# A change to a kernel

A Trainium2 kernel in raw Bass. Each change is traced through the code before it is run; then its result is given, and at the end why.

## The inputs

From the reference program:

~~~python
kernel_name = 'mk_sandwich_d1_jaxref_r2_46a774'
_drawn_inputs = setup_inputs
def setup_inputs(seed: int=0):
    np.random.seed(seed)
    _w = jnp.asarray
    def _L0_attn_setup():
        import jax, jax.numpy as jnp
        import numpy as np
        from jax import lax
        B, T, D, H = (4, 2048, 512, 16)
        d = D // H
        key = jax.random.key(seed)
        k0, k1, k2, k3, k4 = jax.random.split(key, 5)
        s = 1.0 / np.sqrt(D)
        x = jax.random.normal(k0, (B, T, D), dtype=jnp.float32)
        Wv = jax.random.normal(k1, (D, D), dtype=jnp.float32) * s
        Wo = jax.random.normal(k2, (D, D), dtype=jnp.float32) * s
        Wg = jax.random.normal(k3, (H, D), dtype=jnp.float32) * s
        Wb = jax.random.normal(k4, (H, D), dtype=jnp.float32) * s
        return {'x': x, 'Wv': Wv, 'Wo': Wo, 'Wg': Wg, 'Wb': Wb}
    _L0_attn_in = _L0_attn_setup()
    def _L0_ffn_setup():
        import jax, jax.numpy as jnp
        import numpy as np
        LN_EPS = 0.001
        EPS = 1e-05
        QB = 128.0
        def ste_round(x):
            return x + jax.lax.stop_gradient(jnp.round(x) - x)
        key = jax.random.key(seed)
        k1, k2 = jax.random.split(key)
        x = jax.random.normal(k1, (4, 4096, 512), dtype=jnp.float32)
        weight = jax.random.normal(k2, (512, 512), dtype=jnp.float32) * 0.02
        ln_gamma = jnp.ones((512,), dtype=jnp.float32)
        ln_beta = jnp.zeros((512,), dtype=jnp.float32)
        return {'x': x, 'weight': weight, 'ln_gamma': ln_gamma, 'ln_beta': ln_beta}
    _L0_ffn_in = _L0_ffn_setup()
    _d = {'L0_attn_x': _L0_attn_in['x'], 'L0_attn_Wv': _L0_attn_in['Wv'], 'L0_attn_Wo': _L0_attn_in['Wo'], 'L0_attn_Wg': _L0_attn_in['Wg'], 'L0_attn_Wb': _L0_attn_in['Wb'], 'L0_ffn_weight': _L0_ffn_in['weight'], 'L0_ffn_ln_gamma': _L0_ffn_in['ln_gamma'], 'L0_ffn_ln_beta': _L0_ffn_in['ln_beta']}
    _x0 = _d['L0_attn_x']
    _d['L0_attn_x'] = jax.random.normal(jax.random.fold_in(jax.random.key(seed), 1), (4, 4096, 512), dtype=_x0.dtype)
    del _x0
    return _d
def setup_inputs(seed=0):
    import zlib
    import numpy as np
    out = dict(_drawn_inputs(seed))
    spreads = {'L0_ffn_ln_gamma': (1.0, 0.2), 'L0_ffn_ln_beta': (0.0, 0.1)}
    factors = {}
    for name, (base, spread) in spreads.items():
        noise = np.random.default_rng([zlib.crc32(name.encode()), seed]).standard_normal(out[name].shape)
        drawn = base * np.exp(spread * noise) if base else spread * noise
        out[name] = jnp.asarray(drawn.astype(out[name].dtype))
    for name, factor in factors.items():
        out[name] = (out[name] * factor).astype(out[name].dtype)
    return out
~~~

## The kernel

This version passes the check below. Parts that the changes do not touch are left out, as marked.

~~~python
from contextlib import ExitStack
import concourse.bass as bass
from concourse import mybir
ALU = mybir.AluOpType
ACT = mybir.ActivationFunctionType
AX_X = mybir.AxisListType.X
F32 = mybir.dt.float32
F16 = mybir.dt.float16
I32 = mybir.dt.int32
RMAX = bass.bass_isa.ReduceOp.max
RADD = bass.bass_isa.ReduceOp.add
P = 128
B, T, D, H = 4, 4096, 512, 16
HD = D // H
C = P // B
KB = D // P
HB = P // HD
NT = T // C
BODY = 8
HALF = C // 2
LN_EPS = 1e-5
FFN_LN_EPS = 1e-3
QB, Q_EPS = 128.0, 1e-5
NORM2_MIN = 1e-24
LN_SHIFT = 40
G = 4
NG = NT // G
PARTS3 = ((0, 0), (0, 1), (1, 0))
def setup(nc, io, k):
    with ExitStack() as ctx:
        def sb(name, shape, dt=F32):
            return ctx.enter_context(nc.sbuf_tensor(name, shape, dt))
        def sem(name):
            return ctx.enter_context(nc.semaphore(name))
# ... lines 35 to 51 left out
        banks = [ctx.enter_context(nc.psum_tensor(f"sbank{i}", [P, D], F32)) for i in range(2)]
# ... lines 53 to 62 left out
        def _(sp):
            for n, src in (("v", io["Wv"]), ("o", io["Wo"]), ("f", io["Wf"])):
                sp.dma_start(raw[n][:, :, :], src.rearrange("(k p) n -> p k n", p=P)).then_inc(loaded[n], 16)
            sp.dma_start(raw_g[0:H, :], io["Wb"]).then_inc(loaded["g"], 16)
            sp.dma_start(raw_g[H:2 * H, :], io["Wg"]).then_inc(loaded["g"], 16)
            sp.dma_start(gb_rows[0:KB, :], io["gamma"].rearrange("(k p) -> k p", p=P)).then_inc(loaded["rows"], 16)
            sp.dma_start(gb_rows[KB:2 * KB, :], io["beta"].rearrange("(k p) -> k p", p=P)).then_inc(loaded["rows"], 16)
            for dst, src in ((k["gamma_bc"], io["gamma"]), (k["beta_bc"], io["beta"])):
                sp.dma_start(dst[:, :], src.rearrange("(a n) -> a n", a=1).to_broadcast([P, D])).then_inc(loaded["bc"], 16)
            sp.wait_ge(loaded["bc"], 32)
        @block.gpsimd
# ... lines 74 to 118 left out
        def _(act):
# ... lines 120 to 128 left out
            act.wait_ge(turned, len(turns) + 2)
            nc.scalar.activation(k["gb_cols"][:, :], banks[1][:, 0:2 * KB], ACT.Copy).then_inc(rows_s, 1)
            act.wait_ge(rows_s, 1)
        @block.vector
# ... lines 133 to 185 left out
LAG_LOAD = 12
LAG_STATS = 11
LAG_VAR = 10
LAG_XHAT = 9
LAG_TURN = 9
LAG_NORM = 8
LAG_V = 7
LAG_GRAM = 6
LAG_OUT = -1
LAG_Y = -2
LAG_RES = -3
LAG_STATS2 = -4
LAG_Z = -5
LAG_MAX = -6
FIRST, LAST = -LAG_LOAD, NT - 1 - LAG_MAX
def attention(nc, io, k):
    with ExitStack() as ctx:
        def sb(name, shape, dt=F32):
            return ctx.enter_context(nc.sbuf_tensor(name, shape, dt))
        def bank(name):
            return ctx.enter_context(nc.psum_tensor(name, [P, D], F32))
        def sem(name):
            return ctx.enter_context(nc.semaphore(name))
        x_in = sb("x_in", [P, 4, D])
        x_res = sb("x_res", [P, 4, D])
        ln_sum = sb("ln_sum", [P, 2])
        ln_mean = sb("ln_mean", [P, 4, 2])
        ln_var = sb("ln_var", [P, 2])
        ln_sc = sb("ln_sc", [P, 2, 4])
        unread = {(n, m): sb(f"unread_{n}_{m}", [P, D]) for n, m in (("ln", "sum"), ("ln", "var"), ("y", "var"), ("z", "var"))}
        x_hat = sb("x_hat", [P, 4, D])
        x_sq = sb("x_sq", [P, 2, D])
        xt = sb("xt", [P, 4, 2, KB, P], F16)
        ss = sb("ss", [P, 2, H])
        ss_raw = sb("ss_raw", [P, H])
        ss_ln = sb("ss_ln", [P, H])
        rn0 = sb("rn0", [P, 2, H])
        rn_t = sb("rn_t", [P, 2, H])
        rn = sb("rn", [P, 2, H])
        val = sb("val", [P, 8, D])
        g_exp = sb("g_exp", [P, 2, 2 * H])
        g_den = sb("g_den", [P, 2 * H])
        gates = sb("gates", [P, 8, 2 * H])
        gate = sb("gate", [P, 8, H])
        key = sb("key", [P, 2, D])
        key_t = sb("key_t", [P, 8, H, C])
        kt = sb("kt", [P, 2, KB, P])
        kbd = sb("kbd", [P, 2, HB, KB, P])
        key_b = sb("key_b", [P, 8, D])
        b_mask = sb("b_mask", [P, 2, C, H])
        m_t = sb("m_t", [P, C, 2, H])
        sys = sb("sys", [P, 2, C, C])
        t_t = sb("t_t", [P, 2, C, 2, H])
        rhs = sb("rhs", [P, 2, D])
        err = sb("err", [P, 2, D])
        state = sb("state", [P, 2, D])
        pred = sb("pred", [P, D])
        o_g = sb("o_g", [P, 2, D])
        ot = sb("ot", [P, 2, 2, KB, P], F16)
        y_var = sb("y_var", [P, 2])
        y_sc = sb("y_sc", [P, 2, 4])
        x1 = sb("x1", [P, 4, D])
        z_sum = sb("z_sum", [P, 2])
        z_mean = sb("z_mean", [P, 4, 2])
        z_var = sb("z_var", [P, 2])
        z_sc = sb("z_sc", [P, 2, 5])
        z = sb("z", [P, 2, D])
        ps_elim = [bank(f"ps_elim{i}") for i in range(2)]
        ps_ot, ps_v = bank("ps_ot"), bank("ps_v")
        ps_gram, ps_chain, ps_s, ps_y = bank("ps_gram"), bank("ps_chain"), bank("ps_s"), bank("ps_y")
        ps_xt = ps_gram
        ps_g = ps_v
        MULT = 2 * P
        x_loaded = [sem(f"x_loaded{i}") for i in range(4)]
        res_loaded = [sem(f"res_loaded{i}") for i in range(4)]
        x1_stored = [sem(f"x1_stored{i}") for i in range(4)]
        kbd_loaded = [sem(f"kbd_loaded{i}") for i in range(2)]
        gate_done = [sem(f"gate_done{i}") for i in range(8)]
        elim_mult = [sem(f"elim_mult{i}") for i in range(2)]
        elim_prod = [sem(f"elim_prod{i}") for i in range(2)]
        elim_done = [sem(f"elim_done{i}") for i in range(2)]
        names = """first_gate ln_sums ln_mean ln_var ln_veps ln_rstd ln_scale xhat_done sq_done xt_psum xt_hi xt_lo
            ss_sum ss_done ln_done rn0_done rn_sq rn_half rn_done v_psum g_psum v_done gexp_done gden_done gates_done gate_moved
            key_done keyt_done kt_psum kt_done kbd_zero keyb_done bmask_done gram_psum mt_done
            sys_done diag_done tt_done
            pred_psum rhs_done err_psum err_done s_psum state_done
            pred_done o_done ot_psum ot_hi ot_lo y_psum
            y_var y_veps y_rstd x1_done
            z_mean z_var z_gain z_veps z_rstd z_scale z_done z_kept
            max_done min_done""".split()
        s = {n: sem(n) for n in names}
        def spread(a):
            return a.unsqueeze(2).to_broadcast([P, H, HD])
        def heads(a):
            return a.rearrange("p (h e) -> p h e", h=H)
        def on(base, step, lag):
            n = times(base, BODY, step + lag)
            return n, (step + lag) % BODY, not isinstance(n, int) or 0 <= n < NT
        def upto(count):
            return min(count, NT) if isinstance(count, int) else count
        def times(base, many, more):
            return more if base is None else base * many + more
        def wait(eng, semaphore, count):
            if not isinstance(count, int) or count > 0:
                eng.wait_ge(semaphore, count)
        def quads(base, step, lag):
            return times(base, BODY // 4, (step + lag) // 4)
        def halves(base, step, lag):
            return times(base, BODY // 2, (step + lag) // 2)
        def eights(base, step, lag):
            return times(base, BODY // 8, (step + lag) // 8)
        def run(eng, step):
            turns = (NT - LAG_LOAD) // BODY
            for j in range(FIRST, BODY):
                step(None, j)
            with eng.Fori(1, turns) as base:
                for i in range(BODY):
                    step(base, i)
            for j in range(turns * BODY, LAST + 1):
                step(None, j)
        def later(l, part):
            def at(ring):
                return xt[:, ring % 4, part, :, :].rearrange("p k (b t) -> p k b t", b=B)
            return (at(l + 3)[:, :, :, C - 1:C], at(l)[:, :, :, 0:C - 1],
                    ps_xt[:, :].rearrange("p (k b t) -> p k b t", k=KB, b=B))
        block = ctx.enter_context(nc.Block())
        def rows(t, base, step, lag):
            return t[:, bass.ds(times(base, BODY * C, (step + lag) * C), C), :]
        def tile(t, ring):
            return t[:, ring, :]
        @block.sync
        def _(sp):
            def step(base, j):
                n, l, live = on(base, j, LAG_LOAD)
                if live:
# ... lines 321 to 323 left out
                    sp.dma_start(tile(x_in, l % 4), rows(io["x"], base, j, LAG_LOAD)).then_inc(x_loaded[l % 4], 16)
                n, l, live = on(base, j, LAG_GRAM)
                if live:
                    wait(sp, s["gates_done"], n + 1)
# ... lines 328 to 333 left out
                if live:
                    if isinstance(n, int) and n == 0:
                        sp.wait_ge(s["kbd_zero"], 1)
                    wait(sp, s["kt_done"], n + 1)
                    for i in range(HB):
                        sp.dma_start(kbd[HD * i:HD * i + HD, l % 2, i, :, :],
# ... lines 340 to 353 left out
        def _(pool):
            pool.memset(state[:, 0, :], 0.0).then_inc(s["state_done"], 1)
            pool.memset(kbd[:, :, :, :, :], 0.0).then_inc(s["kbd_zero"], 1)
            pool.memset(gates[:, BODY - 1, :], 0.0).then_inc(s["first_gate"], 1)
            def step(base, j):
                n, l, live = on(base, j, LAG_XHAT)
                if live:
                    wait(pool, s["ln_var"], n + 1)
                    wait(pool, s["sq_done"], n - 1)
                    sc = ln_sc[:, l % 2, :]
                    pool.tensor_tensor(sc[:, 2:3], ln_var[:, l % 2:l % 2 + 1], k["ln_eps"][:, :], ALU.add).then_inc(s["ln_veps"], 1)
                    wait(pool, s["ln_veps"], n + 1)
                    pool.tensor_tensor(sc[:, 0:1], sc[:, 2:3], k["neg_half"][:, :], ALU.pow).then_inc(s["ln_rstd"], 1)
                    wait(pool, s["ln_rstd"], n + 1)
                    pool.tensor_tensor(sc[:, 1:2], ln_mean[:, l % 4, 0:1], sc[:, 0:1], ALU.mult).then_inc(s["ln_scale"], 1)
                n, l, live = on(base, j, LAG_STATS2)
                if live:
                    wait(pool, s["x1_done"], n + 1)
                    wait(pool, s["z_var"], n - 3)
                    pool.tensor_tensor(z_mean[:, l % 4, :], z_sum[:, l % 2:l % 2 + 1].to_broadcast([P, 2]), k["mean_scales"][:, :],
                                       ALU.mult).then_inc(s["z_mean"], 1)
                n, l, live = on(base, j, LAG_STATS)
                if live:
                    wait(pool, s["ln_sums"], n + 1)
                    wait(pool, s["ln_var"], n - 3)
                    pool.tensor_tensor(ln_mean[:, l % 4, :], ln_sum[:, l % 2:l % 2 + 1].to_broadcast([P, 2]), k["mean_scales"][:, :],
                                       ALU.mult).then_inc(s["ln_mean"], 1)
                n, l, live = on(base, j, LAG_V)
                if live:
                    wait(pool, s["rn_done"], n + 1)
                    wait(pool, s["keyt_done"], n - 1)
                    wait(pool, s["kt_psum"], n - 1)
                    wait(pool, s["keyb_done"], n - 1)
                    pool.tensor_tensor(heads(key[:, l % 2, :]), heads(x_hat[:, l % 4, :]), spread(rn[:, l % 2, :]),
                                       ALU.mult).then_inc(s["key_done"], 1)
                n, l, live = on(base, j, LAG_GRAM)
                if live:
                    wait(pool, s["gates_done"], n + 1)
                    wait(pool, s["mt_done"], n - 1)
                    wait(pool, s["s_psum"], n - 7)
                    beta = gates[:, l, 0:H]
                    pool.tensor_tensor(b_mask[:, l % 2, :, :], beta.unsqueeze(1).to_broadcast([P, C, H]),
                                       k["neg_mask"][:, :].unsqueeze(2).to_broadcast([P, C, H]), ALU.mult).then_inc(s["bmask_done"], 1)
                    pool.tensor_tensor(heads(key_b[:, l, :]), heads(key[:, l % 2, :]), spread(beta),
                                       ALU.mult).then_inc(s["keyb_done"], 1)
                n, l, live = on(base, j, LAG_RES)
                if live:
                    wait(pool, s["y_var"], n + 1)
                    wait(pool, s["x1_done"], n - 1)
                    sc = y_sc[:, l % 2, :]
                    pool.tensor_tensor(sc[:, 2:3], y_var[:, l % 2:l % 2 + 1], k["attn_eps"][:, :], ALU.add).then_inc(s["y_veps"], 1)
                    wait(pool, s["y_veps"], n + 1)
                    pool.tensor_tensor(sc[:, 0:1], sc[:, 2:3], k["neg_half"][:, :], ALU.pow).then_inc(s["y_rstd"], 1)
                n, l, live = on(base, j, LAG_Z)
                if live:
                    wait(pool, s["z_var"], n + 1)
                    wait(pool, s["z_done"], n - 1)
                    sc = z_sc[:, l % 2, :]
                    pool.tensor_tensor(sc[:, 2:3], z_var[:, l % 2:l % 2 + 1], k["z_gain"][:, :], ALU.mult).then_inc(s["z_gain"], 1)
                    wait(pool, s["z_gain"], n + 1)
                    pool.tensor_tensor(sc[:, 3:4], sc[:, 2:3], k["z_eps"][:, :], ALU.add).then_inc(s["z_veps"], 1)
                    wait(pool, s["z_veps"], n + 1)
                    pool.tensor_tensor(sc[:, 0:1], sc[:, 3:4], k["neg_half"][:, :], ALU.pow).then_inc(s["z_rstd"], 1)
                    wait(pool, s["z_rstd"], n + 1)
                    pool.tensor_tensor(sc[:, 1:2], z_mean[:, l % 4, 0:1], sc[:, 0:1], ALU.mult).then_inc(s["z_scale"], 1)
                    wait(pool, s["z_scale"], n + 1)
                    pool.tensor_copy(k["z_scale"][:, bass.ds(n * 2, 2)], sc[:, 0:2]).then_inc(s["z_kept"], 1)
                n, l, live = on(base, j, 0)
                if live:
                    wait(pool, s["pred_done"], n + 1)
                    wait(pool, s["ot_psum"], n - 1)
                    wait(pool, gate_done[l], eights(base, j, 0) * 16 + 16)
                    pool.tensor_tensor(heads(o_g[:, l % 2, :]), heads(pred[:, :]), spread(gate[:, l, :]),
                                       ALU.mult).then_inc(s["o_done"], 1)
            run(pool, step)
        @block.scalar
        def _(act):
            def step(base, j):
                n, l, live = on(base, j, LAG_STATS)
                if live:
                    act.wait_ge(x_loaded[l % 4], quads(base, j, LAG_STATS) * 16 + 16)
                    wait(act, s["ln_sums"], n)
                    wait(act, s["ln_mean"], n - 1)
                    nc.scalar.activation(unread["ln", "sum"][:, :], x_in[:, l % 4, :], ACT.Copy,
                                         accum_out=ln_sum[:, l % 2:l % 2 + 1]).then_inc(s["ln_sums"], 1)
                n, l, live = on(base, j, LAG_RES)
                if live:
                    wait(act, s["y_psum"], n + 1)
                    wait(act, s["y_var"], n)
                    wait(act, s["y_veps"], n - 1)
                    nc.scalar.activation(unread["y", "var"][:, :], ps_y[:, :], ACT.Square, scale=D ** -0.5,
                                         accum_out=y_var[:, l % 2:l % 2 + 1]).then_inc(s["y_var"], 1)
                n, l, live = on(base, j, LAG_STATS2)
                if live:
                    wait(act, s["z_var"], n)
                    wait(act, s["z_mean"], n + 1)
                    wait(act, s["z_gain"], n - 1)
                    nc.scalar.activation(unread["z", "var"][:, :], x1[:, l % 4, :], ACT.Square, scale=D ** -0.5, bias=z_mean[:, l % 4, 1:2],
                                         accum_out=z_var[:, l % 2:l % 2 + 1]).then_inc(s["z_var"], 1)
                n, l, live = on(base, j, LAG_VAR)
                if live:
                    wait(act, s["ln_var"], n)
                    wait(act, s["ln_mean"], n + 1)
                    wait(act, s["ln_veps"], n - 1)
                    nc.scalar.activation(unread["ln", "var"][:, :], x_in[:, l % 4, :], ACT.Square, scale=D ** -0.5, bias=ln_mean[:, l % 4, 1:2],
                                         accum_out=ln_var[:, l % 2:l % 2 + 1]).then_inc(s["ln_var"], 1)
                n, l, live = on(base, j, LAG_XHAT)
                if live:
                    wait(act, s["ln_scale"], n + 1)
                    act.wait_ge(x_loaded[l % 4], quads(base, j, LAG_XHAT) * 16 + 16)
                    wait(act, s["xt_psum"], n - 3)
                    wait(act, s["key_done"], n - 3)
                    sc = ln_sc[:, l % 2, :]
                    nc.scalar.activation(x_hat[:, l % 4, :], x_in[:, l % 4, :], ACT.Identity,
                                         scale=sc[:, 0:1], bias=sc[:, 1:2]).then_inc(s["xhat_done"], 1)
                    wait(act, s["ss_sum"], n - 1)
                    nc.scalar.activation(x_sq[:, l % 2, :], x_in[:, l % 4, :], ACT.Square,
                                         scale=sc[:, 0:1], bias=sc[:, 1:2]).then_inc(s["sq_done"], 1)
                n, l, live = on(base, j, LAG_NORM)
                if live:
                    wait(act, s["ss_done"], n + 1)
                    wait(act, s["rn0_done"], n)
                    nc.scalar.activation(ss_ln[:, :], ss[:, l % 2, :], ACT.Ln, scale=float(2 ** LN_SHIFT)).then_inc(s["ln_done"], 1)
                    wait(act, s["ln_done"], n + 1)
                    wait(act, s["rn_done"], n - 1)
                    nc.scalar.activation(rn0[:, l % 2, :], ss_ln[:, :], ACT.Exp, scale=-0.5,
                                         bias=k["rn_bias"][:, 0:1]).then_inc(s["rn0_done"], 1)
                n, l, live = on(base, j, LAG_Z)
                if live:
                    wait(act, s["z_scale"], n + 1)
                    wait(act, s["max_done"], n)
                    wait(act, s["min_done"], n)
                    wait(act, s["x1_done"], n + 1)
                    sc = z_sc[:, l % 2, :]
                    nc.scalar.activation(z[:, l % 2, :], x1[:, l % 4, :], ACT.Identity,
                                         scale=sc[:, 0:1], bias=sc[:, 1:2]).then_inc(s["z_done"], 1)
                n, l, live = on(base, j, LAG_V)
                if live:
                    wait(act, s["v_psum"], n + 1)
                    wait(act, s["o_done"], n - 7)
                    wait(act, s["rhs_done"], n - 7)
                    nc.scalar.activation(val[:, l, :], ps_v[:, :], ACT.Copy).then_inc(s["v_done"], 1)
                n, l, live = on(base, j, 0)
                if live:
                    wait(act, s["err_psum"], n + 1)
                    wait(act, s["s_psum"], n - 1)
                    nc.scalar.activation(err[:, l % 2, :], ps_chain[:, :], ACT.Copy).then_inc(s["err_done"], 1)
                n, l, live = on(base, j, LAG_OUT)
                if live:
                    wait(act, s["ot_psum"], n + 1)
                    wait(act, s["y_psum"], n - 1)
                    nc.scalar.activation(ot[:, l % 2, 0, :, :].rearrange("p k t -> p (k t)"), ps_ot[:, :],
                                         ACT.Copy).then_inc(s["ot_hi"], 1)
                n, l, live = on(base, j, LAG_TURN)
                if live:
                    wait(act, s["xt_psum"], n + 1)
                    wait(act, s["g_psum"], n - 3)
                    last, most, src = later(l, 0)
                    nc.scalar.activation(last, src[:, :, :, 0:1], ACT.Copy)
                    nc.scalar.activation(most, src[:, :, :, 1:C], ACT.Copy).then_inc(s["xt_hi"], 1)
                n, l, live = on(base, j, LAG_V)
                if live:
                    wait(act, s["g_psum"], n + 1)
                    wait(act, s["gden_done"], n - 1)
                    nc.scalar.activation(g_exp[:, l % 2, :], ps_g[:, 0:2 * H], ACT.Exp,
                                         scale=k["gate_unit"][:, 0:1]).then_inc(s["gexp_done"], 1)
                n, l, live = on(base, j, 0)
                if live:
                    wait(act, s["s_psum"], n + 1)
                    wait(act, s["pred_psum"], n)
                    nc.scalar.activation(state[:, (l + 1) % 2, :], ps_s[:, :], ACT.Copy).then_inc(s["state_done"], 1)
                n, l, live = on(base, j, LAG_V)
                if live:
                    wait(act, s["kt_psum"], n + 1)
                    wait(act, s["gram_psum"], n - 1)
                    nc.scalar.activation(kt[:, l % 2, :, :].rearrange("p k t -> p (k t)"), ps_v[:, :],
                                         ACT.Copy).then_inc(s["kt_done"], 1)
            nc.scalar.preload_act_table_set("natural_log_exp_and_others")
            run(act, step)
        @block.vector
        def _(dve):
            def pair(base, j, ahead):
                q = j // 2 + ahead
                return times(base, BODY // 2, q), base is not None or 0 <= q < NT // 2, q % 2, times(base, BODY // 4, q // 2)
            def systems(base, j):
                q, live, r, _ = pair(base, j, 2)
                if live and j % 2 == 0:
                    wait(dve, s["mt_done"], q * 2 + 2)
                    wait(dve, s["tt_done"], q - 1)
                    dve.transpose(sys[:, r, :, :], m_t[:, :, :, :].rearrange("p i a h -> p i (a h)")).then_inc(s["sys_done"], 1)
            def diagonal(base, j):
                q, live, r, _ = pair(base, j, 2)
                if live and j % 2 == 0:
                    dve.wait_ge(s["sys_done"], q + 1)
                    flat = sys[:, r, :, :].rearrange("p i k -> p (i k)")
                    dve.memset(flat[:, 0:C * C:C + 1], 1.0).then_inc(s["diag_done"], 1)
            def columns(j):
                return (1, 8) if j % 2 == 0 else (8, HALF)
            def factors(r, c, lo, hi):
                return ps_elim[r][:, MULT:MULT + (C - 1 - lo) * (hi - lo)].rearrange("p (i k) -> p i k", k=hi - lo)
            def multipliers(base, j):
                lo, hi = columns(j)
                for (q, live, r, before), lo, hi in ((pair(base, j, 1), lo + HALF - 1, hi + HALF - 1), (pair(base, j, 2), lo, hi)):
                    if not live:
                        continue
                    if lo == 1:
                        dve.wait_ge(s["diag_done"], q + 1)
                    else:
                        dve.wait_ge(elim_prod[r], before * (C - 2) + (lo - 1))
                    dve.tensor_copy(factors(r, lo, lo, hi), sys[:, r, lo + 1:C, lo:hi]).then_inc(elim_mult[r], 1)
            def solve(base, j, part):
                lo, hi = columns(j)
                mine = range(lo + (hi - lo) * part // 3, lo + (hi - lo) * (part + 1) // 3)
                for c in mine:
                    old = (pair(base, j, 1), c + HALF - 1, lo + HALF - 1, hi + HALF - 1)
                    young = (pair(base, j, 2), c, lo, hi)
                    for (q, live, r, before), c, first, end in (old, young):
# ... lines 571 to 577 left out
                        if c > 1:
                            dve.wait_ge(elim_done[r], before * (C - 2) + (c - 1))
                        dve.tensor_tensor(tmp, factors(r, c, first, end)[:, c - first:C - 1 - first, c - first:c - first + 1].to_broadcast(shape),
                                          sys[:, r, c:c + 1, 0:c].to_broadcast(shape), ALU.mult).then_inc(elim_prod[r], 1)
                    for (q, live, r, before), c, first, end in (old, young):
                        if not live:
# ... lines 584 to 588 left out
            def solved(base, j):
                q, live, r, before = pair(base, j, 1)
                if live and j % 2 == 1:
                    dve.wait_ge(elim_done[r], before * (C - 2) + (C - 2))
                    wait(dve, s["err_psum"], q * 2 - 2)
                    dve.transpose(t_t[:, r, :, :, :].rearrange("p i a h -> p i (a h)"), sys[:, r, :, :]).then_inc(s["tt_done"], 1)
            dve.memset(k["z_ends"][:, 0, :], -3.0e38).then_inc(s["max_done"], 1)
            dve.memset(k["z_ends"][:, 1, :], 3.0e38).then_inc(s["min_done"], 1)
            def step(base, j):
# ... lines 598 to 600 left out
                    wait(dve, s["v_done"], n + 1)
                    wait(dve, s["err_psum"], n - 1)
                    dve.tensor_tensor(rhs[:, l % 2, :], val[:, l, :], ps_chain[:, :], ALU.subtract).then_inc(s["rhs_done"], 1)
                systems(base, j)
                diagonal(base, j)
                multipliers(base, j)
                solve(base, j, 0)
                n, l, live = on(base, j, LAG_NORM)
                y, t = rn0[:, l % 2, :], rn_t[:, :, :]
                if live:
                    wait(dve, s["rn0_done"], n + 1)
                    wait(dve, s["rn_half"], n)
                    dve.tensor_tensor(t[:, 0, :], y, y, ALU.mult).then_inc(s["rn_sq"], 1)
                m, k_l, k_live = on(base, j, LAG_TURN)
                if k_live:
                    wait(dve, s["sq_done"], m + 1)
                    wait(dve, s["ss_done"], m)
                    dve.tensor_reduce(ss_raw[:, :], heads(x_sq[:, k_l % 2, :]), AX_X, ALU.add).then_inc(s["ss_sum"], 1)
                if live:
                    wait(dve, s["rn_sq"], n + 1)
                    wait(dve, s["rn_done"], n)
                    dve.scalar_tensor_tensor(out=t[:, 1, :], in0=t[:, 0, :], scalar=-0.5, in1=ss[:, l % 2, :],
                                             op0=ALU.mult, op1=ALU.mult).then_inc(s["rn_half"], 1)
                if k_live:
                    wait(dve, s["ss_sum"], m + 1)
                    wait(dve, s["ln_done"], m - 1)
                    wait(dve, s["rn_half"], m - 1)
                    dve.tensor_scalar(ss[:, k_l % 2, :], ss_raw[:, :], NORM2_MIN, None, ALU.max).then_inc(s["ss_done"], 1)
                if live:
                    wait(dve, s["rn_half"], n + 1)
                    wait(dve, s["key_done"], n - 1)
                    dve.scalar_tensor_tensor(out=rn[:, l % 2, :], in0=t[:, 1, :], scalar=1.5, in1=y,
                                             op0=ALU.add, op1=ALU.mult).then_inc(s["rn_done"], 1)
                m, m_l, m_live = on(base, j, LAG_GRAM)
                if m_live:
                    wait(dve, s["gram_psum"], m + 1)
                    wait(dve, s["bmask_done"], m + 1)
                    wait(dve, s["sys_done"], times(base, BODY // 2, (j + LAG_GRAM) // 2))
                    dve.tensor_tensor(m_t[:, :, m_l % 2, :], ps_gram[:, :].rearrange("p (i h) -> p i h", h=H),
                                      b_mask[:, m_l % 2, :, :], ALU.mult).then_inc(s["mt_done"], 1)
                n, l, live = on(base, j, LAG_RES)
                if live:
                    wait(dve, s["z_done"], n - 3)
                    if not isinstance(n, int) or n >= 4:
                        dve.wait_ge(x1_stored[l % 4], quads(base, j, LAG_RES) * 16)
                    dve.wait_ge(res_loaded[l % 4], quads(base, j, LAG_RES) * 16 + 16)
                    wait(dve, s["y_rstd"], n + 1)
                    wait(dve, s["z_mean"], n - 1)
                    dve.scalar_tensor_tensor(out=x1[:, l % 4, :], in0=ps_y[:, :], scalar=y_sc[:, l % 2, 0:1], in1=x_res[:, l % 4, :],
                                             op0=ALU.mult, op1=ALU.add, accum_out=z_sum[:, l % 2:l % 2 + 1]).then_inc(s["x1_done"], 1)
                solve(base, j, 1)
                n, l, live = on(base, j, LAG_MAX)
                if live:
                    wait(dve, s["z_done"], n + 1)
                    dve.wait_ge(s["max_done"], n + 1)
                    dve.tensor_tensor(k["z_ends"][:, 0, :], z[:, l % 2, :], k["z_ends"][:, 0, :], ALU.max).then_inc(s["max_done"], 1)
                    dve.wait_ge(s["min_done"], n + 1)
                    dve.tensor_tensor(k["z_ends"][:, 1, :], z[:, l % 2, :], k["z_ends"][:, 1, :], ALU.min).then_inc(s["min_done"], 1)
                o, o_l, o_live = on(base, j, LAG_OUT)
                if o_live:
                    wait(dve, s["ot_hi"], o + 1)
                    wait(dve, s["y_psum"], o - 1)
                    dve.tensor_tensor(ot[:, o_l % 2, 1, :, :].rearrange("p k t -> p (k t)"), ps_ot[:, :],
                                      ot[:, o_l % 2, 0, :, :].rearrange("p k t -> p (k t)"), ALU.subtract).then_inc(s["ot_lo"], 1)
                n, l, live = on(base, j, 0)
                if live:
                    wait(dve, s["err_done"], n + 1)
                    wait(dve, s["o_done"], n)
                    dve.tensor_tensor(pred[:, :], val[:, l, :], ps_chain[:, :], ALU.subtract).then_inc(s["pred_done"], 1)
                n, l, live = on(base, j, LAG_TURN)
                if live:
                    wait(dve, s["xt_hi"], n + 1)
                    wait(dve, s["g_psum"], n - 3)
# ... lines 674 to 677 left out
                if live:
                    wait(dve, s["key_done"], n + 1)
                    wait(dve, s["pred_psum"], n - 7)
                    wait(dve, s["gram_psum"], n - 7)
                    dve.transpose(key_t[:, l, :, :], heads(key[:, l % 2, :])).then_inc(s["keyt_done"], 1)
                n, l, live = on(base, j, LAG_V)
                if live:
# ... lines 685 to 687 left out
                if live:
                    wait(dve, s["gden_done"], n + 1)
                    wait(dve, gate_done[(l + 1) % 8], eights(base, j, LAG_V + 1) * 16)
                    wait(dve, s["keyb_done"], n - 7)
                    wait(dve, s["o_done"], n - 7)
                    dve.reciprocal(gates[:, l, :], g_den[:, :]).then_inc(s["gates_done"], 1)
# ... lines 694 to 697 left out
        def _(pe):
            def blocks():
                for h in range(H):
                    for b in range(B):
                        yield h, slice(C * b, C * b + C), slice(HD * h, HD * h + HD)
            def chain_ready(base, j):
                n, l, live = on(base, j, 0)
                if live:
                    wait(pe, s["pred_done"], n)
                    wait(pe, s["state_done"], n + 1)
                    wait(pe, s["keyt_done"], n + 1)
            def error_ready(base, j):
                n, l, live = on(base, j, 0)
                if live:
                    wait(pe, s["tt_done"], times(base, BODY // 2, j // 2 + 1))
                    wait(pe, s["rhs_done"], n + 1)
            def gram_ready(base, j):
                n, l, live = on(base, j, LAG_GRAM)
                if live:
                    wait(pe, s["xt_lo"], upto(times(base, BODY, j + LAG_TURN)))
                    wait(pe, kbd_loaded[l % 2], halves(base, j, LAG_GRAM) * (16 * HB) + 16 * HB)
            def update_ready(base, j):
                n, l, live = on(base, j, 0)
                if live:
                    wait(pe, s["keyb_done"], n + 1)
                    wait(pe, s["err_done"], n + 1)
            def project(out, lhs, weights, steps):
                for i in steps:
                    kb, (a, w) = i // 3, PARTS3[i % 3]
                    last = pe.matmul(out, lhs[:, a, kb, :], weights[:, w, kb, :], start=(i == 0), stop=(i == 3 * KB - 1))
                return last
            WHOLE = 3 * KB
            PART = WHOLE // 2
            def step(base, j):
# ... lines 732 to 739 left out
                if v_live:
                    wait(pe, s["kt_done"], v)
                    wait(pe, s["xt_lo"], upto(v + 2))
                    project(ps_v[:, :], xt[:, v_l % 4], k["wv"], range(PART - 1))
                gram_ready(base, j)
                if v_live:
                    project(ps_v[:, :], xt[:, v_l % 4], k["wv"], range(PART - 1, PART))
                n, l, live = on(base, j, LAG_GRAM)
                if live:
                    for g in range(KB):
                        for b in range(B):
                            q = slice(C * b, C * b + C)
                            out = ps_gram[q, :].rearrange("p (i h) -> p h i", h=H)[:, HB * g:HB * g + HB, :]
                            last = pe.matmul(out, kt[:, l % 2, g, q], kbd[:, l % 2, :, g, q], start=True, stop=True)
                    last.then_inc(s["gram_psum"], 1)
                if v_live:
                    project(ps_v[:, :], xt[:, v_l % 4], k["wv"], range(PART, WHOLE - 1))
                error_ready(base, j)
                if v_live:
                    project(ps_v[:, :], xt[:, v_l % 4], k["wv"], range(WHOLE - 1, WHOLE)).then_inc(s["v_psum"], 1)
                n, l, live = on(base, j, 0)
                if live:
                    for h, q, e in blocks():
                        last = pe.matmul(ps_chain[q, e], t_t[q, l // 2 % 2, :, l % 2, h], rhs[q, l % 2, e], start=True, stop=True)
                    last.then_inc(s["err_psum"], 1)
                n, l, live = on(base, j, LAG_OUT)
                if live:
                    wait(pe, s["ot_lo"], n)
                    wait(pe, s["o_done"], n + 1)
                    for kb in range(KB):
                        last = pe.transpose(ps_ot[:, P * kb:P * kb + P], o_g[:, l % 2, P * kb:P * kb + P], k["ident"][:, :])
                    last.then_inc(s["ot_psum"], 1)
                n, l, live = on(base, j, LAG_TURN)
                if live:
                    wait(pe, s["mt_done"], upto(times(base, BODY, j + LAG_GRAM + 1)))
                    if not on(base, j, LAG_GRAM)[2]:
                        wait(pe, s["xt_lo"], n)
                    wait(pe, s["xhat_done"], n + 1)
                    for kb in range(KB):
                        last = pe.transpose(ps_xt[:, P * kb:P * kb + P], x_hat[:, l % 4, P * kb:P * kb + P], k["ident"][:, :])
                    last.then_inc(s["xt_psum"], 1)
                if v_live:
                    wait(pe, s["v_done"], v + 1)
                    project(ps_g[:, 0:2 * H], xt[:, v_l % 4], k["wgb"], range(WHOLE)).then_inc(s["g_psum"], 1)
                y, y_l, y_live = on(base, j, LAG_Y)
                if y_live:
                    wait(pe, s["x1_done"], y)
                    wait(pe, s["ot_lo"], y + 1)
                    project(ps_y[:, :], ot[:, y_l % 2], k["wo"], range(PART - 1))
                update_ready(base, j)
                if y_live:
                    project(ps_y[:, :], ot[:, y_l % 2], k["wo"], range(PART - 1, PART))
                n, l, live = on(base, j, 0)
                if live:
                    for h, q, e in blocks():
                        last = pe.matmul(ps_s[q, e], key_b[q, l, e], err[q, l % 2, e],
                                         start=(isinstance(n, int) and n == 0 and h == 0), stop=True, skip_group_check=True)
                    last.then_inc(s["s_psum"], 1)
                if v_live:
                    wait(pe, s["key_done"], v + 1)
                    wait(pe, s["gexp_done"], v + 1)
                    for kb in range(KB):
                        last = pe.transpose(ps_v[:, P * kb:P * kb + P], key[:, v_l % 2, P * kb:P * kb + P], k["ident"][:, :])
                    last.then_inc(s["kt_psum"], 1)
                if y_live:
                    project(ps_y[:, :], ot[:, y_l % 2], k["wo"], range(PART, WHOLE - 1))
                    chain_ready(base, j + 1)
                    project(ps_y[:, :], ot[:, y_l % 2], k["wo"], range(WHOLE - 1, WHOLE)).then_inc(s["y_psum"], 1)
            run(pe, step)
FLAG_LOAD = 5
FLAG_Z = 3
FLAG_T = 2
FLAG_CLIP = 1
FBODY = 8
def feed_forward(nc, io, k):
    with ExitStack() as ctx:
        def sb(name, shape, dt=F32):
            return ctx.enter_context(nc.sbuf_tensor(name, shape, dt))
        def sem(name):
            return ctx.enter_context(nc.semaphore(name))
# ... lines 820 to 843 left out
        ps_z = [ctx.enter_context(nc.psum_tensor(f"ps_z{i}", [P, G * P], F32)) for i in range(KB)]
        ps_f = [ctx.enter_context(nc.psum_tensor(f"ps_f{i}", [P, D], F32)) for i in range(G)]
# ... lines 846 to 850 left out
        def run(eng, step):
            for j in range(-FLAG_LOAD, FBODY):
                step(None, j)
            with eng.Fori(1, NG // FBODY - 1) as base:
                for i in range(FBODY):
                    step(base, i)
            for j in range(NG - FBODY, NG + 1):
                step(None, j)
        def on(base, step, lag):
            g = step + lag if base is None else base * FBODY + (step + lag)
            return g, (step + lag) % FBODY, not isinstance(g, int) or 0 <= g < NG
        def wait(eng, semaphore, count):
            if not isinstance(count, int) or count > 0:
                eng.wait_ge(semaphore, count)
# ... lines 865 to 867 left out
            def step(base, j):
                g, r, live = on(base, j, FLAG_LOAD)
                if live:
                    wait(sp, s["f_res"], (g - (FBODY - 1)) * G)
                    sp.dma_start(x1[:, r, :, :], k["x1_dram"][bass.ds(g * G, G), :, :].rearrange("g p d -> p g d"))\
                      .then_inc(loaded[r], 16)
                g, r, live = on(base, j, -1)
                if live:
                    sp.wait_ge(s["f_res"], g * G + G)
                    for b in range(B):
                        dst = io["out"][b, bass.ds(g * G * C, G * C), :].rearrange("(g t) d -> t g d", g=G)
                        sp.dma_start(dst, res[C * b:C * b + C, r % 2, :, :]).then_inc(stored[r % 2], 16)
# ... lines 880 to 883 left out
        def _(pool):
# ... lines 885 to 887 left out
            def half(base, j, lag, q):
# ... lines 889 to 891 left out
                pair = slice(2 * q, 2 * q + 2)
                eps = y_eps[:, 0:1].to_broadcast([P, 2])
                pool.wait_ge(s["f_stats"], g * G + (2 * q + 2))
                wait(pool, s["f_yn"], (g - 1) * G)
                pool.tensor_tensor(veps[:, q, :], mv[:, r % 2, pair, 1], eps, ALU.add).then_inc(s["f_veps"], 1)
                pool.tensor_tensor(neg[:, q, :], mv[:, r % 2, pair, 0], k["minus_one"][:, 0:1].to_broadcast([P, 2]),
                                   ALU.mult).then_inc(s["f_veps"], 1)
                pool.wait_ge(s["f_veps"], g * 4 + (2 * q + 2))
                pool.tensor_tensor(ysc[:, r % 2, pair, 0], veps[:, q, :], k["neg_half"][:, 0:1].to_broadcast([P, 2]),
                                   ALU.pow).then_inc(s["f_rstd"], 1)
                pool.wait_ge(s["f_rstd"], g * 2 + (q + 1))
# ... lines 903 to 908 left out
            def step(base, j):
                half(base, j, -1, 1)
                half(base, j, 0, 0)
            run(pool, step)
        @block.scalar
        def _(act):
            act.wait_ge(s["f_gb"], 1)
            def inputs(base, j, blocks):
                g, r, live = on(base, j, FLAG_T)
                for kb in blocks if live else ():
                    act.wait_ge(s["f_zt"], g * KB + (kb + 1))
                    if kb == 0:
                        wait(act, s["f_clip"], g)
                    nc.scalar.activation(u[:, kb, :], ps_z[kb][:, :], ACT.Identity, scale=gb[:, kb:kb + 1],
                                         bias=gb[:, KB + kb:KB + kb + 1]).then_inc(s["f_u"], 1)
            def outputs(base, j, lag, q):
                g, r, live = on(base, j, lag)
                for i in (2 * q, 2 * q + 1) if live else ():
                    if i == 2 * q:
                        act.wait_ge(s["f_ysc"], g * 2 + (q + 1))
                    wait(act, s["f_res"], (g - 1) * G + (i + 1))
                    nc.scalar.activation(yn[:, i, :], ps_f[i][:, :], ACT.Identity, scale=ysc[:, r % 2, i, 0:1],
                                         bias=ysc[:, r % 2, i, 1:2]).then_inc(s["f_yn"], 1)
            def step(base, j):
                outputs(base, j, -1, 1)
                g, r, live = on(base, j, FLAG_CLIP)
                if live:
                    act.wait_ge(s["f_clip"], g + 1)
                    wait(act, s["f_y"], (g - 1) * G)
                    nc.scalar.activation(xq[:, r % 2, 0, :, :], uc[:, :, :], ACT.Copy).then_inc(s["f_hi"], 1)
                inputs(base, j, (0, 1))
                outputs(base, j, 0, 0)
                inputs(base, j, (2, 3))
            run(act, step)
        @block.vector
        def _(dve):
            both = [P, 2, D]
            dve.tensor_tensor(ends_g[:, :, :], k["z_ends"][:, :, :], k["gamma_bc"][:, :].unsqueeze(1).to_broadcast(both),
                              ALU.mult).then_inc(s["f_ends_g"], 1)
            dve.wait_ge(s["f_ends_g"], 1)
            dve.tensor_tensor(ends[:, :, :], ends_g[:, :, :], k["beta_bc"][:, :].unsqueeze(1).to_broadcast(both),
                              ALU.add).then_inc(s["f_ends"], 1)
            dve.wait_ge(s["f_ends"], 1)
# ... lines 952 to 966 left out
            def sums(base, j, lag, i):
                g, r, live = on(base, j, lag)
                if live:
                    dve.wait_ge(s["f_y"], g * G + (i + 1))
                    wait(dve, s["f_ysc"], g * 2 - 2)
                    wait(dve, s["f_stats"], (g - 1) * G + (i + 1))
                    dve.bn_stats(raw[:, i, :], ps_f[i][:, :]).then_inc(s["f_sums"], 1)
            def summed(base, j, lag, i):
                g, r, live = on(base, j, lag)
                if live:
                    dve.wait_ge(s["f_sums"], g * G + (i + 1))
            def stats(base, j, lag, i):
                g, r, live = on(base, j, lag)
                if live:
                    dve.bn_aggr(mv[:, r % 2, i, :], raw[:, i, :]).then_inc(s["f_stats"], 1)
            def norm(base, j, tiles):
                g, r, live = on(base, j, FLAG_Z)
                for i in tiles if live else ():
                    if i == 0:
                        dve.wait_ge(loaded[r], (g - r) * (16 // FBODY) + 16)
                        wait(dve, s["f_zt"], (g - 1) * KB)
                        dve.wait_ge(s["f_sc"], g + 1)
                    dve.tensor_scalar(z[:, r % 2, i, :], x1[:, r, i, :], sc[:, r % 2, i, 0:1], sc[:, r % 2, i, 1:2],
                                      ALU.mult, ALU.add).then_inc(s["f_z"], 1)
# ... lines 991 to 1021 left out
            def turn(base, j, kb):
                g, r, live = on(base, j, FLAG_T)
                if live:
                    if kb == 0:
                        pe.wait_ge(s["f_z"], g * G + G)
                    wait(pe, s["f_u"], (g - 1) * KB + (kb + 1))
                    for i in range(G):
                        last = pe.transpose(ps_z[kb][:, P * i:P * i + P], z[:, r % 2, i, P * kb:P * kb + P], k["ident"][:, :])
                    last.then_inc(s["f_zt"], 1)
# ... lines 1031 to 1044 left out
def build(nc, x, Wv, Wo, Wg, Wb, Wf, gamma, beta, out):
    io = dict(x=x, Wv=Wv, Wo=Wo, Wg=Wg, Wb=Wb, Wf=Wf, gamma=gamma, beta=beta, out=out)
    with ExitStack() as ctx:
        def sb(name, shape, dt=F32):
            return ctx.enter_context(nc.sbuf_tensor(name, shape, dt))
        k = dict(
# ... lines 1051 to 1059 left out
            x1_dram=nc.dram_tensor("x1_scratch", (NT, P, D), F32).ap(),
# ... lines 1061 to 1064 left out
_INS = ["L0_attn_x", "L0_attn_Wv", "L0_attn_Wo", "L0_attn_Wg", "L0_attn_Wb", "L0_ffn_weight", "L0_ffn_ln_gamma", "L0_ffn_ln_beta"]
def kernel(**inputs):
# ... lines 1067 to 1072 left out
    for name in _INS:
        a = _np.ascontiguousarray(inputs[name])
        arrays[f"in_{name}"] = a
        args.append(nc.dram_tensor(f"in_{name}", a.shape, _mybir.dt.from_np(a.dtype), kind="ExternalInput").ap())
    out = nc.dram_tensor("out_0", (B, T, D), F32, kind="ExternalOutput").ap()
# ... lines 1078 to 1081 left out
~~~

## The check

Each version is built for the chip and then run in the instruction-level simulator with its race detector on. The run must end, and the outputs must be finite and agree with the reference within bounds. A version can fail by a data race, a semaphore race, a deadlock, NaN or inf, wrong values, a read of memory that it has not written, or a refusal by the build. The simulator fills memory that was never written with NaN and refuses most reads of bytes that still belong to an earlier tile. The race detector takes semaphore waits and drains, with what follows from them, as order. Queue order serves between TensorE's matmuls and transposes, except in the row-tile case below; on another engine it does not order a compute instruction's write after an earlier compute instruction's read, whatever the distance. It also counts as data races, when nothing orders them, two engines on one PSUM bank and 32-partition quadrant, reads included; two matmuls from different row tiles of one tiling mode into one bank and quadrant; and two Pool instructions in which different Q7 cores both read or both write the same 16 partitions, the cores being counted from each operand's start partition. A wait on an engine's compute instruction covers its earlier compute instructions. Most reads of SBUF or PSUM bytes last written under another tensor's name are refused, padding included.

## Change 1, to the kernel above

~~~diff
--- before.py
+++ after.py
@@ -232,7 +232,8 @@
         kt = sb("kt", [P, 2, KB, P])
         kbd = sb("kbd", [P, 2, HB, KB, P])
         key_b = sb("key_b", [P, 8, D])
-        b_mask = sb("b_mask", [P, 2, C, H])
+        b_mask = sb("b_mask", [P, C, H])
+        gram = sb("gram", [P, C, H])
         m_t = sb("m_t", [P, C, 2, H])
         sys = sb("sys", [P, 2, C, C])
         t_t = sb("t_t", [P, 2, C, 2, H])
@@ -266,7 +267,7 @@
         elim_done = [sem(f"elim_done{i}") for i in range(2)]
         names = """first_gate ln_sums ln_mean ln_var ln_veps ln_rstd ln_scale xhat_done sq_done xt_psum xt_hi xt_lo
             ss_sum ss_done ln_done rn0_done rn_sq rn_half rn_done v_psum g_psum v_done gexp_done gden_done gates_done gate_moved
-            key_done keyt_done kt_psum kt_done kbd_zero keyb_done bmask_done gram_psum mt_done
+            key_done keyt_done kt_psum kt_done kbd_zero keyb_done bmask_done gram_psum gram_done mt_done
             sys_done diag_done tt_done
             pred_psum rhs_done err_psum err_done s_psum state_done
             pred_done o_done ot_psum ot_hi ot_lo y_psum
@@ -389,10 +390,10 @@
                 n, l, live = on(base, j, LAG_GRAM)
                 if live:
                     wait(pool, s["gates_done"], n + 1)
-                    wait(pool, s["mt_done"], n - 1)
+                    wait(pool, s["mt_done"], n)
                     wait(pool, s["s_psum"], n - 7)
                     beta = gates[:, l, 0:H]
-                    pool.tensor_tensor(b_mask[:, l % 2, :, :], beta.unsqueeze(1).to_broadcast([P, C, H]),
+                    pool.tensor_tensor(b_mask[:, :, :], beta.unsqueeze(1).to_broadcast([P, C, H]),
                                        k["neg_mask"][:, :].unsqueeze(2).to_broadcast([P, C, H]), ALU.mult).then_inc(s["bmask_done"], 1)
                     pool.tensor_tensor(heads(key_b[:, l, :]), heads(key[:, l % 2, :]), spread(beta),
                                        ALU.mult).then_inc(s["keyb_done"], 1)
@@ -418,6 +419,12 @@
                     pool.tensor_tensor(sc[:, 1:2], z_mean[:, l % 4, 0:1], sc[:, 0:1], ALU.mult).then_inc(s["z_scale"], 1)
                     wait(pool, s["z_scale"], n + 1)
                     pool.tensor_copy(k["z_scale"][:, bass.ds(n * 2, 2)], sc[:, 0:2]).then_inc(s["z_kept"], 1)
+                n, l, live = on(base, j, LAG_GRAM)
+                if live:
+                    wait(pool, s["gram_done"], n + 1)
+                    wait(pool, s["bmask_done"], n + 1)
+                    wait(pool, s["sys_done"], times(base, BODY // 2, (j + LAG_GRAM) // 2))
+                    pool.tensor_tensor(m_t[:, :, l % 2, :], gram[:, :, :], b_mask[:, :, :], ALU.mult).then_inc(s["mt_done"], 1)
                 n, l, live = on(base, j, 0)
                 if live:
                     wait(pool, s["pred_done"], n + 1)
@@ -487,6 +494,11 @@
                     sc = z_sc[:, l % 2, :]
                     nc.scalar.activation(z[:, l % 2, :], x1[:, l % 4, :], ACT.Identity,
                                          scale=sc[:, 0:1], bias=sc[:, 1:2]).then_inc(s["z_done"], 1)
+                n, l, live = on(base, j, LAG_GRAM)
+                if live:
+                    wait(act, s["gram_psum"], n + 1)
+                    wait(act, s["mt_done"], n)
+                    nc.scalar.activation(gram[:, :, :].rearrange("p i h -> p (i h)"), ps_gram[:, :], ACT.Copy).then_inc(s["gram_done"], 1)
                 n, l, live = on(base, j, LAG_V)
                 if live:
                     wait(act, s["v_psum"], n + 1)
@@ -631,13 +643,6 @@
                     wait(dve, s["key_done"], n - 1)
                     dve.scalar_tensor_tensor(out=rn[:, l % 2, :], in0=t[:, 1, :], scalar=1.5, in1=y,
                                              op0=ALU.add, op1=ALU.mult).then_inc(s["rn_done"], 1)
-                m, m_l, m_live = on(base, j, LAG_GRAM)
-                if m_live:
-                    wait(dve, s["gram_psum"], m + 1)
-                    wait(dve, s["bmask_done"], m + 1)
-                    wait(dve, s["sys_done"], times(base, BODY // 2, (j + LAG_GRAM) // 2))
-                    dve.tensor_tensor(m_t[:, :, m_l % 2, :], ps_gram[:, :].rearrange("p (i h) -> p i h", h=H),
-                                      b_mask[:, m_l % 2, :, :], ALU.mult).then_inc(s["mt_done"], 1)
                 n, l, live = on(base, j, LAG_RES)
                 if live:
                     wait(dve, s["z_done"], n - 3)
@@ -771,7 +776,7 @@
                     last.then_inc(s["ot_psum"], 1)
                 n, l, live = on(base, j, LAG_TURN)
                 if live:
-                    wait(pe, s["mt_done"], upto(times(base, BODY, j + LAG_GRAM + 1)))
+                    wait(pe, s["gram_done"], upto(times(base, BODY, j + LAG_GRAM + 1)))
                     if not on(base, j, LAG_GRAM)[2]:
                         wait(pe, s["xt_lo"], n)
                     wait(pe, s["xhat_done"], n + 1)
~~~

### Trace

1. The hunks in order.
- `b_mask` shrinks from `[P, 2, C, H]` to `[P, C, H]`; a new SBUF tensor `gram` `[P, C, H]` appears.
- A new semaphore, `gram_done`.
- Pool's `LAG_GRAM` block: `mt_done` wait goes from n - 1 to n; the mask write loses its slot index.
- Pool gets a second `LAG_GRAM` block after `LAG_Z`: waits on `gram_done`, `bmask_done`, `sys_done`, then writes `m_t[:, :, l % 2, :]`.
- ScalarE gets a block after `LAG_Z`: waits `gram_psum` n + 1 and `mt_done` n, copies `ps_gram` to `gram`.
- VectorE loses the `m_t` product with its waits on `gram_psum`, `bmask_done`, `sys_done`.
- TensorE's `LAG_TURN` wait changes from `mt_done` to `gram_done`, same count.

2. Space and legality. Old `b_mask` was 2·32·16·4 = 4096 bytes per partition; now 2048 + 2048. The sum is unchanged. Pool's new product reads `gram` and `b_mask` and writes `m_t`, all SBUF fp32 with shape [128, 32, 16], all from partition 0, so each Q7 core keeps its own 16 partitions. The Trainium skill's PSUM page bars GpSimd from PSUM, and that is why `ps_gram` now passes through ScalarE, which may read it. The copy is 512 fp32 to 512 fp32; the `(i h)` order matches the way the matmul writes `"p (i h) -> p h i"`. One semaphore more leaves the printed total below the 256 on the core, of which some are reserved. These close.

3. `gram` by hand. Tile 0 is at step -6, tile 1 at -5. ScalarE writes tile n after `wait(act, s["mt_done"], n)`; for n = 1 that is 1, which Pool's product of tile 0 sets when it has finished reading `gram`. Pool reads tile n after `gram_done` n + 1. In a loop trip, base = 1, i = 0: n = 14, waits 14 and 15. Last: n = 127, waits 127 and 128. First read follows first write, under the same name.

4. `b_mask`, now one slot. Does the mask of tile n overwrite one still being read? `wait(pool, s["mt_done"], n)` stands ahead of the write, and the reader is Pool's own product of tile n - 1, which increments `mt_done` to n. That increment is issued one step earlier on the same queue, so the wait cannot block for ever. The read after write inside Pool has `wait(pool, s["bmask_done"], n + 1)`.

5. `m_t`, two slots read as a pair by `systems`. Pool waits `sys_done` for (j + 6)//2 = n//2. For n = 2 (step -4) the count is 1, given by VectorE's transpose of pair 0 at step -4. For n = 3 it is again 1. In the loop base·4 + (i + 6)//2 equals n//2, since 8·base is even. The transpose waits `mt_done` q·2 + 2, thus both tiles. `mt_done` and `sys_done` each still have one incrementing engine, so no wait can be met by differing increments.

6. Is there a cycle? At step j:
- PE's `LAG_TURN` waits for `gram_done` j + 7, set by ScalarE at step j.
- Before that copy ScalarE must pass `LAG_Z`, needing `z_scale` of tile j - 5, from Pool step j ahead of the new Pool block.
- Pool up to there needs `y_var` of tile j - 3 (ScalarE step j, earlier block; its `y_psum` came at PE step j - 1), `rn_done` of tile j + 7 and `gates_done` of tile j + 6 (VectorE step j - 1), `s_psum` n - 7 = j - 1, and `kt_psum` j + 6, set at PE step j - 2.
- `gram_psum` j + 7 comes from PE step j before `LAG_TURN`.
- The copy's `mt_done` needs Pool step j - 1, which needs `sys_done` from VectorE step j - 1 at latest; that VectorE transpose needs `mt_done` of tile j + 4 at most, Pool step j - 2.
Pool's new block at step j needs VectorE's `systems` of step j, which sits after `rhs` and needs nothing from Pool's later lag-0 block of step j. `rhs_done` and `error_ready` lie ahead in the same way. Every edge goes to an earlier place, so no cycle closes.

7. PSUM bank `ps_gram`, shared with `ps_xt`. PE's gram of step j waits `xt_lo` for tile j + 8, so VectorE's last read of the bank is over, and `xt_lo` itself follows `xt_hi`. The transpose then waits `gram_done`. What of steps 120 and 121, where `LAG_TURN` is dead (last live step 118) and grams 126 and 127 overwrite the bank? Step 119's `update_ready` waits `err_done` 120, and ScalarE issues that copy after its step-119 gram copy; a wait on an engine's compute instruction covers its earlier compute instructions. The same holds at step 120 for tile 127. At the opening, step -6 is the first gram and the count there is 1.

8. Waits lost by VectorE. `gram_psum` protected nothing else unnamed: `t_t` and `rhs` have `err_psum`, `key_t` has `pred_psum` and `gram_psum` n - 7, `xt` low has `g_psum` n - 3. `bmask_done` had also carried `gates_done` of the previous step, hence the end of the last reciprocal's read of `g_den`. The lines that write `g_den` are left out, so whether they hold their own wait is unseen. VectorE nevertheless waits on its own later work between the two: `wait(dve, s["rn_sq"], n + 1)` at step j comes after the reciprocal of step j - 1 in the queue and covers it. `LAG_NORM` is dead at step 120 only among live `LAG_V` steps; there the printed `y_rstd` wait follows Pool's `gates_done` wait of that step. `sys_done` reached no further than `diagonal`'s own wait on it.

9. Waits lost by PE. `mt_done` had carried VectorE's earlier reads. Each later PE write names its own: `ot_lo` n for `ps_ot`, `x1_done` for `ps_y`, `pred_done` for `ps_chain`, `v_done` and `gexp_done` for `ps_v`. Pool's former `mt_done` wait on VectorE carried nothing more: `key` has `keyt_done`, `kt_psum` and `keyb_done`; `key_b` has `s_psum`; `o_g` has `ot_psum`. `gates` is still protected from VectorE by `keyb_done` n - 7, issued after the mask.

10. Neighbours of the additions. ScalarE's `z` and `val` writes touch neither `gram` nor the bank. Pool's `o_g` product after the new one uses other bytes. Both new blocks reassign n, l, live, and the following blocks reassign them again. Values: the same fp32 product by the same mask, with an exact fp32 copy in between.

11. Weighing. No fault was found. The riskiest new access is ScalarE's read of `ps_gram` in the closing steps where `LAG_TURN` no longer guards the bank; `wait(pe, s["err_done"], n + 1)` in `update_ready` closes it. The omitted lines of `step` and `solve` leave a small doubt. The forecast is that this version passes.

Verdict before the run: it passes the check (chance of passing: 91 in 100).

### Result

The version passed the check. It also gave the right result on a Trainium2 chip.

## Why change 1 passed

A near version deadlocked:

~~~text
DeadlockException: Deadlock detected!
simulate(): machine quiescent with 5 timeline(s) still parked — deadlock:
  Core 0: ACT waits for PL, PL waits for ACT.
  The program has branches, so an instruction said to be still to come may never run.
  Core 0: ACT is stuck at I-3121 (EventSemaphore, just before kernel.py:495): z_scale (Sem211) is 0 and must be >= 1. PL I-1334 (TensorTensor, kernel.py:425) would add 1, but comes 5 instructions after I-1325, where PL is stuck; 31 more instructions would add to it.
[cut]
~~~

From that version to this one:

~~~diff
--- before.py
+++ after.py
@@ -406,10 +406,4 @@
                     wait(pool, s["y_veps"], n + 1)
                     pool.tensor_tensor(sc[:, 0:1], sc[:, 2:3], k["neg_half"][:, :], ALU.pow).then_inc(s["y_rstd"], 1)
-                n, l, live = on(base, j, LAG_GRAM)
-                if live:
-                    wait(pool, s["gram_done"], n + 1)
-                    wait(pool, s["bmask_done"], n + 1)
-                    wait(pool, s["sys_done"], times(base, BODY // 2, (j + LAG_GRAM) // 2))
-                    pool.tensor_tensor(m_t[:, :, l % 2, :], gram[:, :, :], b_mask[:, :, :], ALU.mult).then_inc(s["mt_done"], 1)
                 n, l, live = on(base, j, LAG_Z)
                 if live:
@@ -426,4 +420,10 @@
                     wait(pool, s["z_scale"], n + 1)
                     pool.tensor_copy(k["z_scale"][:, bass.ds(n * 2, 2)], sc[:, 0:2]).then_inc(s["z_kept"], 1)
+                n, l, live = on(base, j, LAG_GRAM)
+                if live:
+                    wait(pool, s["gram_done"], n + 1)
+                    wait(pool, s["bmask_done"], n + 1)
+                    wait(pool, s["sys_done"], times(base, BODY // 2, (j + LAG_GRAM) // 2))
+                    pool.tensor_tensor(m_t[:, :, l % 2, :], gram[:, :, :], b_mask[:, :, :], ALU.mult).then_inc(s["mt_done"], 1)
                 n, l, live = on(base, j, 0)
                 if live:
~~~

The likeliest break was a wait cycle between Pool and ScalarE. In one step, ScalarE's `LAG_Z` block starts with `wait(act, s["z_scale"], n + 1)`, and the new copy that increments `gram_done` stands behind it in the same stream. Pool therefore has to issue the chain ending in `.then_inc(s["z_scale"], 1)` before it waits on `gram_done`. The passing version does: its `m_t` block follows `LAG_Z`.

The near version puts `wait(pool, s["gram_done"], n + 1)` ahead of `LAG_Z`. The first live `LAG_Z` is step 5, tile 0, where gram is tile 11. The message shows ACT stuck with `z_scale` 0, needing 1, while PL I-1334, which would add it, comes after I-1325, where PL is stuck. PL's own semaphore is cut from the message, so the wait is likely `gram_done` at 12. Steps before 5 escape because `LAG_Z` is not yet live. The rule comes from the code and the message: each engine's waits stand in program order, so two engines must not stand at waits where each waits for an increment that the other issues only after its own wait.

The narrowing of `b_mask` holds by `wait(pool, s["mt_done"], n)`, and the reuse of `ps_gram` by the `gram_done` wait before the transposes.

The trace in hindsight. The forecast was right. Step 6 decided it: it places `z_scale` "from Pool step j ahead of the new Pool block", which is exactly the order that the near version reverses. The printed attention semaphores come to 93 with `gram_done`, consistent with step 2.

Step 11 names the closing-step read of `ps_gram` as riskiest; its guard through `err_done` 120 at step 119 does hold, but the run of the near version points to the Pool order instead. Step 8 left the `g_den` writer unseen and closed it through `rn_sq` and, at step 120, `y_rstd`; the pass settles that doubt for the check. The chip also gave the right result.

To carry over. When work moves to another engine and gains a producer there, list both engines' blocks of one step in issue order, and check that the two cannot stand at waits where each waits for an increment that the other issues only after its own wait; include the first step at which every block is live.
